# A change to a kernel

A Trainium2 kernel in raw Bass. Each change is traced through the code before it is run; then its result is given, and at the end why.

## The inputs

From the reference program:

~~~python
kernel_name = 'mk_lm_tower_d2_tok_ids512_r4_0eac89'
~~~

The reference program's inputs, by name, type and shape:

~~~text
x: int32 [8, 1024]
L0_tok_bin_embeddings: float32 [51, 128]
L0_tok_w1: float32 [1, 128]
L0_tok_b1: float32 [128]
L0_tok_w2: float32 [128, 128]
L0_tok_b2: float32 [128]
L0_attn_ln1_g: float32 [128]
L0_attn_ln1_b: float32 [128]
L0_attn_ln2_g: float32 [128]
L0_attn_ln2_b: float32 [128]
L0_attn_time_decay: float32 [128]
L0_attn_tm_q: float32 [1, 1, 128]
L0_attn_tm_k: float32 [1, 1, 128]
L0_attn_tm_v: float32 [1, 1, 128]
L0_attn_tm_g: float32 [1, 1, 128]
L0_attn_Wq: float32 [128, 128]
L0_attn_Wk: float32 [128, 128]
L0_attn_Wv: float32 [128, 128]
L0_attn_Wg: float32 [128, 128]
L0_attn_Wo: float32 [128, 128]
L0_attn_rms_scale: float32 [128]
L0_attn_W1: float32 [512, 128]
L0_attn_W2: float32 [128, 512]
L0_ffn_Wr: float32 [128, 8]
L0_ffn_W1: float32 [8, 128, 512]
L0_ffn_b1: float32 [8, 512]
L0_ffn_W2: float32 [8, 512, 128]
L0_ffn_b2: float32 [8, 128]
L1_attn_Lambda_re: float32 [128, 64]
L1_attn_Lambda_im: float32 [128, 64]
L1_attn_P: float32 [128, 64, 2]
L1_attn_B: float32 [128, 64, 2]
L1_attn_C: float32 [128, 64, 2]
L1_attn_D: float32 [128]
L1_attn_log_step: float32 [128]
L1_ffn_gate_w: float32 [4, 128]
L1_ffn_thr_w: float32 [1, 128]
L1_ffn_fc1_w: float32 [4, 128, 128]
L1_ffn_lora_A: float32 [4, 128, 16]
L1_ffn_lora_B: float32 [4, 16, 128]
L1_ffn_fc2_w: float32 [4, 128, 128]
~~~

## The kernel

This version passes the check below. Parts that the changes do not touch are left out, as marked.

~~~python
import numpy as np
import concourse.bass as bass
from concourse import mybir
from contextlib import ExitStack
F32 = mybir.dt.float32
I32 = mybir.dt.int32
U32 = mybir.dt.uint32
ALU = mybir.AluOpType
ACT = mybir.ActivationFunctionType
AX = mybir.AxisListType
P = 128
BATCH, SEQ, D = 8, 1024, 128
TILES = SEQ // P
NT = BATCH * TILES
TOK = BATCH * SEQ
HALF = 512
BINS = 51
class Steps:
    def __init__(self, eng, sem, i=0, per=0):
        self.eng, self.sem, self.base, self.per, self.n = eng, sem, i * per, per, 0
    def link(self, ins):
        ins.then_inc(self.sem, 1)
        self.n += 1
# ... lines 24 to 37 stand in the diff
        bank = self.banks[:, self.used, 0:int(np.prod(shape[1:]))]
        self.used += 1
        if len(shape) == 3:
            bank = bank.rearrange("p (a b) -> p a b", b=shape[2])
        return bank
# ... lines 43 to 48 stand in the diff
    with ExitStack() as ctx:
        m = Mem(nc, ctx, "ld", k["banks"])
        s_in, s_ps, s_cp = m.sem("in"), m.sem("turned"), m.sem("copied")
        s_id = m.sem("identity")
        raw = m.sb("raw", [P, 24, P])
        rows = [m.ps((P, P)) for i in range(2)]
# ... lines 55 to 101 left out
def embed_tokens(nc, w, k, H):
    with ExitStack() as ctx:
        m = Mem(nc, ctx, "tok", k["banks"])
# ... lines 105 to 139 left out
        NG = TOK // HALF
        with nc.Block() as block:
# ... lines 142 to 148 left out
            @block.tensor
            def _(pe):
                pe.wait_ge(s_f, 2)
                nc.tensor.transpose(pp[0][:, 0:NT], til_f[:, :], k["ident"][0:NT, 0:NT]).then_inc(s_w, 1)
                nc.tensor.transpose(pp[1][:, 0:P], w2[:, :], k["ident"][:, :]).then_inc(s_w, 1)
                pe.wait_ge(s_wc, 3)
# ... lines 155 to 161 stand in the diff
                                         start=True, stop=True).then_inc(s_h[u], 1)
                    for u in range(2):
                        pe.wait_ge(s_relu[u], i + 1)
                        pe.wait_ge(s_sub[u], i)
                        for s in range(4):
                            nc.tensor.matmul(psim[u][:, s, 0:BINS], hT[u][:, P * s:P * s + P], simw[:, :],
# ... lines 168 to 178 left out
                    for u in range(2):
                        pe.wait_ge(s_pTc[u], i + 1)
                        pe.wait_ge(s_out[u], i)
                        for s in range(2):
                            ins = nc.tensor.matmul(pe_[u][:, 2 * P * s:2 * P * s + 2 * P], pT[u][:, P * s:P * s + P], k["bins"][:, :],
                                                   start=True, stop=True, skip_group_check=True)
# ... lines 185 to 191 stand in the diff
                        nc.scalar.activation(hT[u][:, :], ph[u][:, :], ACT.Relu, bias=k["b1"]).then_inc(s_relu[u], 1)
                    for u in range(2):
                        act.wait_ge(s_sub[u], i + 1)
                        nc.scalar.activation(prob[u][:, :, 1:BINS], ex[u][:, :, 1:BINS], ACT.Exp).then_inc(s_exp[u], 1)
                    for u in range(2):
                        act.wait_ge(s_pT[u], i + 1)
# ... lines 198 to 203 left out
            def _(dve):
# ... lines 205 to 208 left out
                nc.vector.tensor_copy(til_f[:, :], til_i[:, :]).then_inc(s_f, 1)
                dve.wait_ge(s_w, 2)
                nc.vector.tensor_copy(w2T[:, :], pp[1][:, 0:P]).then_inc(s_wc, 1)
                nc.vector.tensor_scalar(live[:, :], pp[0][:, 0:NT], 0.0, None, ALU.not_equal).then_inc(s_wc, 1)
                nc.vector.tensor_scalar(dead[:, :], pp[0][:, 0:NT], 0.0, None, ALU.is_equal).then_inc(s_wc, 1)
                dve.wait_ge(s_w, 4)
# ... lines 215 to 221 stand in the diff
                        dve.wait_ge(s_exp[u], i)
                        st.link(nc.vector.tensor_reduce(mx[u][:, :], psim[u][:, :, 1:BINS], AX.X, ALU.max))
                        nc.vector.tensor_tensor(ex[u][:, :, 1:BINS], psim[u][:, :, 1:BINS], spread(mx[u][:, :], BINS - 1),
                                                ALU.subtract).then_inc(s_sub[u], 1)
                    for u in range(2):
                        dve.wait_ge(s_exp[u], i + 1)
# ... lines 228 to 234 left out
def constants(nc, m):
    k = {n: m.sb(n, [P, P]) for n in ("ident", "ones", "Wq", "Wk", "Wv", "Wg", "Wo")}
    k["banks"] = m.ctx.enter_context(nc.psum_tensor("banks", [P, 8, HALF], F32))
# ... lines 238 to 272 left out
def attention(nc, w, k, H, X2):
    with ExitStack() as ctx:
        m = Mem(nc, ctx, "at", k["banks"])
# ... lines 276 to 301 left out
        PS = k["banks"]
# ... lines 303 to 306 left out
        with nc.Block() as block:
            @block.sync
            def _(sp):
                for dst, src in ((see, "c_see"), (heads, "c_heads"), (up, "c_up"), (down, "c_down")):
                    sp.dma_start(dst[:, :], w[src]).then_inc(S["in"], 16)
                sp.wait_ge(S["in"], 64)
            @block.gpsimd
            def _(pool):
                nc.gpsimd.memset(half[:, :], 0.5).then_inc(S["ready"], 1)
# ... lines 316 to 322 stand in the diff
                    nc.gpsimd.tensor_tensor(rstd[:, :], var[:, :], k["neg_half"][:, 0:TILES], ALU.pow).then_inc(S["rstd2"], 1)
                    pool.wait_ge(S["ssv"], b + 1)
                    nc.gpsimd.tensor_tensor(root[:, :], ssv[:, :], half[:, :], ALU.pow).then_inc(S["root"], 1)
                    pool.wait_ge(S["exp"], 2 * b + 2)
                    nc.gpsimd.tensor_tensor(qk[:, :], q[:, :], kk[:, :], ALU.mult).then_inc(S["diag"], 1)
                    nc.gpsimd.tensor_tensor(kend[:, :].rearrange("p (n t) -> p n t", t=P), kk[:, :].rearrange("p (n t) -> p n t", t=P),
# ... lines 329 to 334 left out
            @block.scalar
            def _(act):
                act.wait_ge(S["lam"], 1)
                nc.scalar.activation(lnl[:, 1:2], lnl[:, 0:1], ACT.Exp).then_inc(S["lam"], 1)
                act.wait_ge(S["lam"], 3)
# ... lines 340 to 346 stand in the diff
                                             bias=k["ln1_b"], scale=k["ln1_g"]).then_inc(S["hs"], 1)
                    for j in range(4):
                        act.wait_ge(S["proj"], 4 * b + j + 1)
                        dst = (q, kk)[j // 2][:, HALF * (j % 2):HALF * (j % 2) + HALF]
                        nc.scalar.copy(dst, PS[:, j, :]).then_inc(S["proj_sb"], 1)
# ... lines 352 to 358 left out
                    nc.scalar.copy(vT[:, :], PS[:, 2:4, :].rearrange("p a b -> p (a b)")).then_inc(S["vsb"], 1)
                    act.wait_ge(S["g"], b + 1)
                    nc.scalar.activation(gT[:, :], PS[:, 4:6, :].rearrange("p a b -> p (a b)"), ACT.Tanh, scale=0.5).then_inc(S["gsb"], 1)
                    for n in range(TILES - 1):
                        act.wait_ge(S["kt"], (TILES - 1) * b + n + 1)
# ... lines 364 to 370 stand in the diff
                        for t in range(4):
                            ins = nc.tensor.transpose(PS[:, j, P * t:P * t + P], xn[:, 4 * j + t, :], k["ident"][:, :])
                        ins.then_inc(S["turned"], 1)
                    for j in range(4):
                        if j % 2 == 0:
# ... lines 376 to 465 left out
            def _(dve):
                nc.vector.memset(hs[:, 0:1], 0.0)
                st0 = Steps(dve, S["dve"])
                st0.link(nc.vector.tensor_scalar(lnl[:, 0:1], k["time_decay"], 80.0, None, ALU.min))
                nc.vector.tensor_copy(um[:, 0:1], lnl[:, 0:1]).then_inc(S["lam"], 1)
                dve.wait_ge(S["lam"], 2)
                nc.vector.tensor_scalar(lnl[:, 0:1], lnl[:, 1:2], -1.0, -1e4, ALU.mult, ALU.max).then_inc(S["lam"], 1)
# ... lines 473 to 479 stand in the diff
                    for t in range(TILES):
                        ins = nc.vector.tensor_scalar(x[:, t, :], H[:, b * TILES + t, :], mean[:, t:t + 1], rstd[:, t:t + 1], ALU.subtract, ALU.mult)
                    st.link(ins)
                    normalise_stats(nc, dve, st, lambda t: x[:, t, :], stats, mean, sqm, var).then_inc(S["var2"], 1)
                    dve.wait_ge(S["rstd2"], b + 1)
# ... lines 485 to 545 left out
EXPERTS, FF, CAP = 8, 512, 1024
NBLK = CAP // P
ROW = P + EXPERTS
def row_stats(nc, k, src, mean, rstd, tag):
    with ExitStack() as ctx:
        m = Mem(nc, ctx, tag, k["banks"])
# ... lines 552 to 554 left out
        with nc.Block() as block:
            @block.vector
            def _(dve):
                nc.vector.memset(expo[:, :], -0.5)
                with dve.Fori(0, NT // 4) as i:
# ... lines 560 to 568 left out
def mlp(nc, w, k, H, X2, mean, rstd):
    with ExitStack() as ctx:
        m = Mem(nc, ctx, "mlp", k["banks"])
        xn = [m.sb(f"xn{u}", [P, 4, P]) for u in range(2)]
        hT = [m.sb(f"hT{u}", [P, HALF]) for u in range(2)]
        hid = [m.sb(f"hid{u}", [P, 4, HALF]) for u in range(2)]
        pt = [m.ps() for u in range(2)]
        pf = [m.ps() for f in range(4)]
        po = [m.ps((P, 4, P)) for u in range(2)]
# ... lines 578 to 588 stand in the diff
                        for t in range(4):
                            n = (i * 2 + u) * 4 + t
                            ins = nc.vector.tensor_scalar(xn[u][:, t, :], X2[:, n, :], mean[:, bass.ds(n, 1)], rstd[:, bass.ds(n, 1)],
                                                          ALU.subtract, ALU.mult)
                        ins.then_inc(s_xn[u], 1)
                    for u in range(2):
                        g = bass.ds((i * 2 + u) * 4, 4)
                        st.link(nc.vector.tensor_tensor(H[:, g, :], H[:, g, :], X2[:, g, :], ALU.add))
                        dve.wait_ge(s_down[u], i + 1)
                        nc.vector.tensor_tensor(H[:, g, :], H[:, g, :], po[u][:, :, :], ALU.add).then_inc(s_out[u], 1)
# ... lines 599 to 605 stand in the diff
                        nc.scalar.activation(hT[u][:, :], pt[u][:, :], ACT.Identity, bias=k["ln2_b"], scale=k["ln2_g"]).then_inc(s_h[u], 1)
                    for u in range(2):
                        act.wait_ge(s_down[u], i)
                        for f in range(4):
                            act.wait_ge(s_up[u], 4 * i + f + 1)
# ... lines 611 to 617 stand in the diff
                        for t in range(4):
                            ins = nc.tensor.transpose(pt[u][:, P * t:P * t + P], xn[u][:, t, :], k["ident"][:, :])
                        ins.then_inc(s_turned[u], 1)
                    for u in range(2):
                        pe.wait_ge(s_h[u], i + 1)
                        for f in range(4):
# ... lines 624 to 640 left out
def moe_route(nc, w, k, H, mean, rstd, rows, acc, lists):
    with ExitStack() as ctx:
        m = Mem(nc, ctx, "rt", k["banks"])
        Wr = m.sb("Wr", [P, EXPERTS])
        before, ids, iota = m.sb("before", [P, P]), m.sb("ids", [P, 2 * NT]), m.sb("iota", [P, P])
        xn = [m.sb(f"xn{u}", [P, 4, P]) for u in range(2)]
        xT = [m.sb(f"xT{u}", [P, HALF]) for u in range(2)]
        E8 = lambda n, dt=F32: m.sb(n, [P, EXPERTS], dt)
        EN = lambda n, dt=F32: m.sb(n, [P, EXPERTS, NT], dt)
        lg, below, mask, eq, pref, tot = EN("lg"), EN("below"), EN("mask"), EN("eq"), EN("pref"), EN("tot")
        expo, prob = EN("expo"), m.sb("prob", [P, NT, EXPERTS])
# ... lines 652 to 654 left out
        mx8, dg = m.sb("mx8", [EXPERTS, 1]), m.sb("dg", [EXPERTS, EXPERTS])
# ... lines 656 to 662 left out
        pl = [m.ps((P, 4, EXPERTS)) for u in range(2)]
# ... lines 664 to 671 left out
        G = NT // 4
        rows_v = rows.rearrange("(n p) c -> p n c", p=P)
        acc_v = acc.rearrange("(n p) c -> p n c", p=P)
        with nc.Block() as block:
            @block.sync
            def _(sp):
# ... lines 678 to 684 stand in the diff
                for u in range(2):
                    sp.wait_ge(s_row[u], 16 * G // 2)
                sp.wait_ge(s_acc, 16)
# ... lines 688 to 694 stand in the diff
                        for t in range(4):
                            n = (i * 2 + u) * 4 + t
                            ins = nc.vector.tensor_scalar(xn[u][:, t, :], H[:, n, :], mean[:, bass.ds(n, 1)], rstd[:, bass.ds(n, 1)],
                                                          ALU.subtract, ALU.mult)
                        ins.then_inc(s_xn[u], 1)
                    for u in range(2):
                        dve.wait_ge(s_lg[u], i + 1)
# ... lines 702 to 708 stand in the diff
                        nc.scalar.copy(xT[u][:, :], pt[u][:, :]).then_inc(s_xT[u], 1)
# ... lines 710 to 716 stand in the diff
                        for t in range(4):
                            ins = nc.tensor.transpose(pt[u][:, P * t:P * t + P], xn[u][:, t, :], k["ident"][:, :])
                        ins.then_inc(s_turned[u], 1)
                    for u in range(2):
                        pe.wait_ge(s_xT[u], i + 1)
                        pe.wait_ge(s_lgc[u], i)
# ... lines 723 to 727 left out
        with nc.Block() as block:
            @block.tensor
            def _(pe):
                pe.wait_ge(s_dve, 1)
                nc.tensor.transpose(pa[0:EXPERTS, 0:P], mx[:, :], k["ident"][:, :]).then_inc(s_pe, 1)
                pe.wait_ge(s_dve, 3)
                nc.tensor.matmul(pb[:, 0:EXPERTS], k["ones"][0:EXPERTS, :], dg[:, :], start=True, stop=True).then_inc(s_pe, 1)
                pe.wait_ge(s_dve, 5)
                nc.tensor.matmul(pa[:, 0:EXPERTS], k["ones"][:, :], cnt[:, :], start=True, stop=True).then_inc(s_pe, 1)
                with pe.Fori(0, ROUNDS) as r:
                    pe.wait_ge(s_cnt, r + 1)
                    nc.tensor.matmul(pb[:, 0:EXPERTS], k["ones"][:, :], cnt[:, :], start=True, stop=True).then_inc(s_mask, 1)
                pe.wait_ge(s_dve2, 1)
                nc.tensor.matmul(pa[:, 0:EXPERTS], k["ones"][:, :], cnt[:, :], start=True, stop=True)
# ... lines 742 to 751 left out
            def _(dve):
# ... lines 753 to 755 left out
                st.link(nc.vector.tensor_reduce(mx8[:, :], pa[0:EXPERTS, 0:P], AX.X, ALU.max))
                st.link(nc.vector.tensor_scalar(dg[:, :], k["ident"][0:EXPERTS, 0:EXPERTS], mx8[:, 0:1], None, ALU.mult))
                dve.wait_ge(s_pe, 2)
                nc.vector.tensor_copy(mx[:, :], pb[:, 0:EXPERTS]).then_inc(s_dve3, 1)
# ... lines 760 to 764 left out
                st.link(nc.vector.reciprocal(rs[:, :], pa[:, 0:EXPERTS]))
                st.link(nc.vector.tensor_tensor(prob[:, :, :], expo[:, :, :].rearrange("p e t -> p t e"),
                                                rs[:, :].unsqueeze(1).broadcast_to([P, NT, EXPERTS]), ALU.mult))
                nc.vector.memset(lists[:, EXPERTS, :], 0)
# ... lines 769 to 771 left out
                with dve.Fori(0, ROUNDS) as r:
# ... lines 773 to 776 left out
                    s2.link(nc.vector.scalar_tensor_tensor(out=take[:, :], in0=pb[:, 0:EXPERTS], scalar=float(CAP), in1=bit[:, :],
# ... lines 778 to 787 left out
                nc.vector.tensor_scalar(need[:, :], pa[:, 0:EXPERTS], -1.0, float(CAP), ALU.mult, ALU.add)
                def ahead(within, whole):
                    st.link(nc.vector.tensor_copy(flat(tot), whole))
                    for e in range(EXPERTS):
# ... lines 792 to 807 left out
                st.link(nc.vector.tensor_copy(flat(blk), flat(blki)))
            @block.sync
            def _(sp):
                sp.wait_ge(s_dve, 7)
                sp.dma_start(rows_v[:, :, P:ROW], prob[:, :, :]).then_inc(s_in, 16)
                sp.wait_ge(s_in, 80)
# ... lines 814 to 820 stand in the diff
                    dve.wait_ge(s_list, e)
                    nc.vector.tensor_tensor(rhs[:, :, 0:8], oneb[:, :, :], spread(ids[:, 0:NT], 8), ALU.mult)
                    st.link(nc.vector.tensor_tensor(rhs[:, :, 8:16], oneb[:, :, :], spread(ids[:, NT:2 * NT], 8), ALU.mult))
                    for c in range(NT // 8):
                        dve.wait_ge(s_oused[c % 2], 4 * e + c // 2)
                        nc.vector.tensor_tensor(onep[c % 2][:, :, :], iota[:, :].unsqueeze(1).broadcast_to([P, 8, P]),
                                                spread(part[:, e, bass.ds(8 * c, 8)], P), ALU.is_equal).then_inc(s_onep[c % 2], 1)
                    dve.wait_ge(s_list, e + 1)
                    st.link(nc.vector.tensor_copy(half_id[:, :], pa[:, 0:16]))
                    st.link(nc.vector.scalar_tensor_tensor(out=lists[:, e, :], in0=half_id[:, 0:8], scalar=float(P), in1=half_id[:, 8:16],
                                                           op0=ALU.mult, op1=ALU.add))
# ... lines 832 to 838 stand in the diff
                        for t in range(8):
                            n = 8 * c + t
                            ins = nc.tensor.matmul(pa[:, 0:16], onep[c % 2][:, t, :], rhs[:, n, :], start=(n == 0), stop=(n == NT - 1))
                        if c < NT // 8 - 1:
                            ins.then_inc(s_oused[c % 2], 1)
                    ins.then_inc(s_oused[(NT // 8 - 1) % 2], 1)
                    nc.tensor.matmul(pb[0:1, 0:1], rhs[:, 0, 0:1], rhs[:, 0, 0:1], start=True, stop=True).then_inc(s_list, 1)
def moe_experts(nc, w, k, rows, acc, lists):
    with ExitStack() as ctx:
        m = Mem(nc, ctx, "ex", k["banks"])
# ... lines 849 to 852 left out
        b1r, b1 = m.sb("b1r", [EXPERTS * 4, P]), m.sb("b1", [P, EXPERTS * 4])
# ... lines 854 to 863 left out
        s_w, s_idx, s_gather, s_used, s_y, s_scatter, s_down_e = (two(n) for n in ("w", "idx", "gather", "used", "y", "scatter", "down_e"))
# ... lines 865 to 868 left out
        with nc.Block() as block:
# ... lines 870 to 873 left out
            def _(pe):
                pe.wait_ge(s_b1, 16)
                nc.tensor.transpose(pt[0][:, 0:EXPERTS * 4], b1r[:, :], k["ident"][0:EXPERTS * 4, 0:EXPERTS * 4]).then_inc(s_b1, 1)
            @block.vector
            def _(dve):
                dve.wait_ge(s_b1, 17)
                nc.vector.tensor_copy(b1[:, :], pt[0][:, 0:EXPERTS * 4]).then_inc(s_b1, 1)
# ... lines 881 to 887 stand in the diff
                        sp.dma_start(W1[u][:, :], W1_d[e].rearrange("a d f -> (a d) f")).then_inc(s_w[u], 16)
                        sp.dma_start(W2[u][:, :, :], W2_d[e].rearrange("a (f p) d -> p (a f) d", p=P)).then_inc(s_w[u], 16)
                        sp.dma_start(b2[u][:, :], w["L0_ffn_b2"][e, :]).then_inc(s_w[u], 16)
                for u in range(2):
                    sp.wait_ge(s_w[u], 48 * EXPERTS // 2)
            @block.gpsimd
            def _(pool):
# ... lines 895 to 900 left out
                for i in range(EXPERTS // 2):
                    gather(1, i)
                    for u in range(2):
# ... lines 904 to 909 left out
                            nc.gpsimd.indirect_dma_start(acc, bass.IndirectOffsetOnAxis(ap=idx[u][:, c:c + 1], axis=0), y[u][:, c, :], None,
                                                         compute_op=ALU.add).then_inc(s_scatter[u], 16)
                        if u == 0 and i < EXPERTS // 2 - 1:
                            gather(0, i + 1)
                pool.wait_ge(s_scatter[1], 16 * NBLK * EXPERTS // 2)
# ... lines 915 to 921 stand in the diff
                        dve.wait_ge(s_gather[u], 16 * NBLK * (i + 1))
                        dve.wait_ge(s_scatter[u], 16 * NBLK * i)
                        nc.vector.tensor_copy(bs[u][:, :], b1[:, bass.ds((i * 2 + u) * 4, 4)])
                        nc.vector.tensor_copy(wt[u][:, :], sel[u][:, :, bass.ds(i * 2 + (P + u), 1)].rearrange("p a b -> p (a b)")).then_inc(s_wt[u], 1)
                        dve.wait_ge(s_wt[u], i + 1)
# ... lines 927 to 931 left out
                            ins.then_inc(s_out[h], 1)
                        dve.wait_ge(s_out[1], 2 * i + u + 1)
                        nc.vector.tensor_copy(y[u][0:1, 0, 0:1], y[u][0:1, 0, 0:1]).then_inc(s_y[u], 1)
                        if u == 0:
                            dve.wait_ge(s_scatter[0], 16 * NBLK * (i + 1))
# ... lines 937 to 943 stand in the diff
                            act.wait_ge(s_up[h], 4 * (2 * i + u))
                            nc.scalar.copy(selT[h][:, :], pt[h][:, :]).then_inc(s_selT[h], 1)
                        act.wait_ge(s_wt[u], i + 1)
                        for h in range(2):
                            act.wait_ge(s_down[h], 2 * i + u)
                            for f in range(4):
                                act.wait_ge(s_up[h], 4 * (2 * i + u) + f + 1)
# ... lines 951 to 957 stand in the diff
                        pe.wait_ge(s_w[u], 48 * (i + 1))
                        for h in range(2):
                            pe.wait_ge(s_selT[h], n)
                            for t in range(4):
                                ins = nc.tensor.transpose(pt[h][:, P * t:P * t + P], sel[u][:, 4 * h + t, 0:P], k["ident"][:, :])
# ... lines 963 to 980 left out
def reload(nc, H, acc):
    with ExitStack() as ctx:
        m = Mem(nc, ctx, "rl")
# ... lines 984 to 989 left out
TAPS, LORA, FEXP = BATCH, 16, 4
def ffn(nc, w, k, H, mean, rstd, out):
    with ExitStack() as ctx:
        m = Mem(nc, ctx, "ff", k["banks"])
# ... lines 994 to 1018 left out
        G = NT // 4
# ... lines 1020 to 1052 left out
                    r = slice(LORA * e, LORA * e + LORA)
                    nc.vector.tensor_copy(spreadM[e][:, r], pt[1][:, r])
                    nc.vector.tensor_copy(spreadM[e][:, ER + LORA * e:ER + LORA * e + LORA], pt[1][:, r]).then_inc(s_tc, 1)
                dve.wait_ge(s_t, 2)
                nc.vector.tensor_copy(M[0:ER, 0:D], po[0][0:ER, 0, :])
                nc.vector.tensor_copy(M[ER:2 * ER, D:2 * D], po[0][ER:2 * ER, 0, :]).then_inc(s_tc, 1)
# ... lines 1059 to 1065 stand in the diff
                        for t in range(4):
                            n = (i * 2 + u) * 4 + t
                            ins = nc.vector.tensor_scalar(xn[u][:, t, :], H[:, n, :], mean[:, bass.ds(n, 1)], rstd[:, bass.ds(n, 1)],
                                                          ALU.subtract, ALU.mult)
                        ins.then_inc(s_xn[u], 1)
                    for u in range(2):
# ... lines 1072 to 1089 left out
                        nc.vector.tensor_tensor(wl[u][:, :, :].rearrange("p t (e r) -> p t e r", e=FEXP), wl[u][:, :, :].rearrange("p t (e r) -> p t e r", e=FEXP),
                                                ex[u][:, :, :].unsqueeze(3).broadcast_to([P, 4, FEXP, LORA]), ALU.mult).then_inc(s_wl[u], 1)
                    for u in range(2):
                        dve.wait_ge(s_o[u], i + 1)
                        dve.wait_ge(s_store[u], 16 * i)
                        nc.vector.tensor_tensor(yo[u][:, :, :], H[:, bass.ds((i * 2 + u) * 4, 4), :], po[u][:, :, :], ALU.add).then_inc(s_y[u], 1)
# ... lines 1096 to 1102 stand in the diff
                        nc.scalar.copy(xT[u][:, :], pt[u][:, :]).then_inc(s_xT[u], 1)
                    for u in range(2):
                        for e in range(FEXP):
                            act.wait_ge(s_fc1[u], FEXP * i + e + 1)
                            nc.scalar.activation(hid[u][:, e, :], pf[e % 2][:, :], ACT.Relu).then_inc(s_hid[u], 1)
                    for u in range(2):
                        act.wait_ge(s_lowc[u], i + 1)
                        act.wait_ge(s_wl[u], i)
                        nc.scalar.activation(ex[u][:, :, :], lg[u][:, :, 0:FEXP], ACT.Exp)
                        nc.scalar.activation(sg[u][:, :], lg[u][:, :, FEXP:FEXP + 1].rearrange("p a b -> p (a b)"), ACT.Tanh, scale=0.5).then_inc(s_exp[u], 1)
                    for u in range(2):
                        act.wait_ge(s_wlt[u], i + 1)
# ... lines 1115 to 1121 stand in the diff
                        for t in range(4):
                            ins = nc.tensor.transpose(pt[u][:, P * t:P * t + P], xn[u][:, t, :], k["ident"][:, :])
                        ins.then_inc(s_turned[u], 1)
                    for u in range(2):
                        pe.wait_ge(s_xT[u], i + 1)
                        for e in range(FEXP):
# ... lines 1128 to 1149 left out
                        ins.then_inc(s_wlt[u], 1)
                    for u in range(2):
                        pe.wait_ge(s_wlT[u], i + 1)
                        pe.wait_ge(s_y[u], i)
                        for t in range(2):
                            ins = nc.tensor.matmul(po[u][:, 2 * t:2 * t + 2, :].rearrange("p a b -> p (a b)"), wlT[u][:, P * t:P * t + P], M[:, :], start=True, stop=True, skip_group_check=True)
# ... lines 1156 to 1162 stand in the diff
                for u in range(2):
                    sp.wait_ge(s_store[u], 16 * G // 2)
MODES = 64
LQ = SEQ // 2 // P
NF = 8
COMPLEX = range(2, NF)
# ... lines 1169 to 1217 left out
def ssm_kernel(nc, w, k, Kt):
    with ExitStack() as ctx:
        m = Mem(nc, ctx, "sk", k["banks"])
# ... lines 1221 to 1248 left out
        with nc.Block() as block:
# ... lines 1250 to 1263 left out
            def _(pe):
# ... lines 1265 to 1272 left out
                    for c in range(2):
                        n = 2 + 2 * j + c
                        ins = nc.tensor.transpose(pb[:, 64 * n:64 * n + 64], r3[:, j, c::2], I64)
                ins.then_inc(s_pe, 1)
                pe.wait_ge(s_k, 1)
                for a in range(2):
# ... lines 1279 to 1285 stand in the diff
                        for q in range(LQ):
                            ins = nc.tensor.matmul(ps[u][:, q, :], R[u][:, P * q:P * q + P], W2[:, i * 2 + u, :, :].rearrange("p a b -> p (a b)"),
                                                   start=True, stop=True, skip_group_check=True)
                        ins.then_inc(s_S[u], 1)
                pe.wait_ge(s_k, 4)
                for t in range(4):
# ... lines 1292 to 1295 left out
                        ins = nc.tensor.matmul(dst, ksin[:, q, c], PQ[:, q, 1, :], start=False, stop=(q == 3), skip_group_check=True)
                        if q == 1:
                            nc.tensor.matmul(dst, alt[:, :], p512[:, :], start=False, stop=True, skip_group_check=True)
                ins.then_inc(s_pe, 1)
            @block.scalar
            def _(act):
# ... lines 1302 to 1308 stand in the diff
                    for u in range(2):
                        act.wait_ge(s_S[u], i + 1)
                        nc.scalar.copy(SS[:, :, i * 2 + u, :], ps[u][:, :, :]).then_inc(s_Sc[u], 1)
            @block.vector
            def _(dve):
                st = Steps(dve, s_dve)
# ... lines 1315 to 1357 left out
                times(3, 2, mr, mi, True)
                dve.wait_ge(s_in, 16 * 13)
                nc.vector.tensor_copy(t1[:, 0, 0:1], t2[:, 0, 0:1]).then_inc(s_k, 1)
                nc.vector.tensor_copy(t1[:, 0, 1:2], t2[:, 0, 0:1]).then_inc(s_k, 1)
                for a in range(2):
# ... lines 1363 to 1369 stand in the diff
                    for u in range(2):
                        dve.wait_ge(s_den[u], i + 1)
                        dve.wait_ge(s_S[u], i)
                        nc.vector.reciprocal(R[u][:, :], sqr[u][:, :]).then_inc(s_R[u], 1)
                for u in range(2):
# ... lines 1375 to 1423 left out
def ssm_convolve(nc, w, k, H, mean, rstd, Kt):
    with ExitStack() as ctx:
        m = Mem(nc, ctx, "sc", k["banks"])
        at, NM = matrix_at()
        fwd, inv = m.sb("fwd", [P, NM, P]), m.sb("inv", [P, NM, P])
        NB = 2
        W_ = NB * P
        xu = m.sb("xu", [P, 4, 2, NB, P])
# ... lines 1432 to 1435 left out
        T1 = [m.sb(f"T1{u}", [P, 2, NB, P]) for u in range(2)]
        T2 = [m.sb(f"T2{u}", [P, 2, NB, P]) for u in range(2)]
# ... lines 1438 to 1442 left out
        s_y, s_tile, s_used, s_z, s_zc, s_h, s_prod, s_t, s_zs, s_pool = (m.sem(n) for n in ("y", "tile", "used", "z", "zc", "h", "prod", "t", "zs", "pool"))
# ... lines 1444 to 1471 left out
        with nc.Block() as block:
# ... lines 1473 to 1477 left out
            @block.tensor
            def _(pe):
                pe.wait_ge(s_in, 32)
                pe.wait_ge(s_kf, 1)
                for c in range(NF):
# ... lines 1483 to 1489 stand in the diff
                            pe.wait_ge(s_used, NF * i + c - 3)
                        forward(c, lambda p_: pf[c % 4][:, W_ * p_:W_ * p_ + W_], NB).then_inc(s_tile, 1)
                    pe.wait_ge(s_prod, NF * i + NF)
                    for j, (cs_, kind) in enumerate(results):
                        if j >= 4:
# ... lines 1495 to 1499 left out
                            for c in cs_:
                                for src, mat in (((0, 0), (1, 1)), ((0, 2), (1, 0)))[kind]:
                                    ins = nc.tensor.matmul(pz[j % 4][:, W_ * h:W_ * h + W_], inv[:, at[c, h] + mat, :], YF[:, c, src, :],
                                                           start=(n == 0), stop=(n == 2 * len(cs_) - 1), skip_group_check=True)
                                    n += 1
# ... lines 1505 to 1518 stand in the diff
                        o = lambda p_: YF[:, c, p_, :].rearrange("p (b h) -> p b h", b=NB)
                        nc.gpsimd.tensor_tensor(o(0), T1[u][:, 0], T2[u][:, 1], SUB)
                        nc.gpsimd.tensor_tensor(o(1), T1[u][:, 1], T2[u][:, 0], ADD).then_inc(s_prod, 1)
            @block.vector
            def _(dve):
# ... lines 1524 to 1531 left out
                    if c:
                        nc.vector.tensor_copy(KA[:, c, 1, :], src(0))
                        ins = nc.vector.tensor_copy(KB[:, c, :], src(1))
                    else:
                        ins = nc.vector.tensor_scalar(KB[:, c, :], src(1), dc[:, 0:1], None, MUL)
                st.link(ins)
# ... lines 1538 to 1544 stand in the diff
                            n = (i * NB + b) * TILES + t
                            ins = nc.vector.tensor_scalar(xu[:, t // 2, t % 2, b, :], H[:, n, :], mean[:, bass.ds(n, 1)], rstd[:, bass.ds(n, 1)], SUB, MUL)
                    s2.link(ins)
                    dve.wait_ge(s_tile, NF * i)
                    split(lambda j: xu[:, j].rearrange("p w b h -> p (w b h)"), NB, s2).then_inc(s_y, 1)
                    for c in range(NF):
# ... lines 1551 to 1556 left out
                        src = pf[c % 4][:, :].rearrange("p (c b h) -> p c b h", c=2, b=NB)
                        TT(T1[u][:, :, :, :], src, KA[:, c, :, :].unsqueeze(2).broadcast_to([P, 2, NB, P]), MUL)
                        TT(T2[u][:, :, :, :], src, KB[:, c, :].unsqueeze(1).unsqueeze(1).broadcast_to([P, 2, NB, P]), MUL).then_inc(s_used, 1)
# ... lines 1560 to 1578 left out
                    for j, y in enumerate((z0, r1, z4, i1)):
                        for b in range(NB):
                            dst = H[:, bass.ds((i * NB + b) * TILES + 2 * j, 2), :]
                            ins = TT(dst, dst, y.rearrange("p (w b h) -> p w b h", w=2, b=NB)[:, :, b, :], ADD)
                    ins.then_inc(s_h, 1)
                    dve.wait_ge(s_h, i + 1)
                    s2.close()
# ... lines 1586 to 1591 stand in the diff
        m = Mem(nc, ctx, "all")
        k = constants(nc, m)
        H = m.sb("H", [P, NT, D])
        mean, rstd = m.sb("mean", [P, NT]), m.sb("rstd", [P, NT])
        load_constants(nc, w, k)
        embed_tokens(nc, w, k, H)
        with ExitStack() as ctx2:
            X2 = Mem(nc, ctx2, "x2").sb("X2", [P, NT, D])
            attention(nc, w, k, H, X2)
            row_stats(nc, k, X2, mean, rstd, "st_mlp")
            mlp(nc, w, k, H, X2, mean, rstd)
        row_stats(nc, k, H, mean, rstd, "st_moe")
        with ExitStack() as ctx2:
            lists = Mem(nc, ctx2, "moe").sb("lists", [P, EXPERTS + 1, NBLK], I32)
            moe_route(nc, w, k, H, mean, rstd, rows, acc, lists)
            moe_experts(nc, w, k, rows, acc, lists)
        reload(nc, H, acc)
        row_stats(nc, k, H, mean, rstd, "st_ssm")
# ... lines 1610 to 1615 left out
def kernel(**inputs):
# ... lines 1617 to 1626 left out
    out = nc.dram_tensor("out_0", (BATCH, SEQ, D), F32, kind="ExternalOutput").ap()
# ... lines 1628 to 1630 left out
~~~

## The check

Each version is built for the chip and then run in the instruction-level simulator with its race detector on. The run must end, and the outputs must be finite and agree with the reference within bounds. A version can fail by a data race, a semaphore race, a deadlock, NaN or inf, wrong values, a read of memory that it has not written, or a refusal by the build. The simulator fills memory that was never written with NaN and refuses most reads of bytes that still belong to an earlier tile. The race detector takes semaphore waits and drains, with what follows from them, as order. Queue order serves between TensorE's matmuls and transposes, except in the row-tile case below; on another engine it does not order a compute instruction's write after an earlier compute instruction's read, whatever the distance. It also counts as data races, when nothing orders them, two engines on one PSUM bank and 32-partition quadrant, reads included; two matmuls from different row tiles of one tiling mode into one bank and quadrant; and two Pool instructions in which different Q7 cores both read or both write the same 16 partitions, the cores being counted from each operand's start partition. A wait on an engine's compute instruction covers its earlier compute instructions. Most reads of SBUF or PSUM bytes last written under another tensor's name are refused, padding included.

## Change 1, to the kernel above

~~~diff
--- before.py
+++ after.py
@@ -24,14 +24,11 @@
         self.eng.wait_ge(self.sem, self.base + self.n)
     def close(self):
         assert self.n == self.per, (self.n, self.per)
+USED = []
 class Mem:
     def __init__(self, nc, ctx, tag, banks=None):
         self.nc, self.ctx, self.tag, self.banks, self.used, self.sems = nc, ctx, tag, banks, 0, []
-        ctx.callback(self.clear)
-    def clear(self):
-        if self.sems:
-            self.nc.clear_and_free_semaphores(self.sems)
-            self.nc.all_engine_barrier()
+        ctx.callback(USED.extend, self.sems)
     def sb(self, name, shape, dt=F32):
         return self.ctx.enter_context(self.nc.sbuf_tensor(f"{self.tag}_{name}", shape, dt))
     def ps(self, shape=(P, HALF)):
@@ -43,6 +40,13 @@
     def sem(self, name):
         self.sems.append(self.nc.alloc_semaphore(f"{self.tag}_{name}"))
         return self.sems[-1]
+def reset_used(nc):
+    nc.clear_and_free_semaphores(USED)
+    USED.clear()
+def passes(eng, n):
+    yield 0
+    with eng.Fori(1, n) as i:
+        yield i
 def spread(ap, n):
     return ap.unsqueeze(2).broadcast_to([ap.shape[0], ap.shape[1], n])
 def load_constants(nc, w, k):
@@ -155,7 +159,7 @@
                 nc.tensor.matmul(ph[0][:, 0:BINS], w2T[:, :], k["binsT"][:, :], start=True, stop=True).then_inc(s_w, 1)
                 nc.tensor.matmul(ph[1][0:1, 0:BINS], b2[:, :], k["binsT"][:, :], start=True, stop=True).then_inc(s_w, 1)
                 pe.wait_ge(s_wc, 7)
-                with pe.Fori(0, NG // 2) as i:
+                for i in passes(pe, NG // 2):
                     for u in range(2):
                         pe.wait_ge(s_relu[u], i)
                         nc.tensor.matmul(ph[u][:, :], w1[:, :], tok_f[0:1, bass.ds((i * 2 + u) * HALF, HALF)],
@@ -185,7 +189,7 @@
                         ins.then_inc(s_emb[u], 1)
             @block.scalar
             def _(act):
-                with act.Fori(0, NG // 2) as i:
+                for i in passes(act, NG // 2):
                     for u in range(2):
                         act.wait_ge(s_h[u], i + 1)
                         act.wait_ge(s_sim[u], i)
@@ -215,7 +219,7 @@
                 nc.vector.tensor_copy(simw[:, :], ph[0][:, 0:BINS]).then_inc(s_wc, 1)
                 nc.vector.tensor_copy(simb[:, :], ph[1][0:1, 0:BINS]).then_inc(s_wc, 1)
                 dve.wait_ge(s_wc, 7)
-                with dve.Fori(0, NG // 2) as i:
+                for i in passes(dve, NG // 2):
                     st = Steps(dve, s_dve, i, 8)
                     for u in range(2):
                         dve.wait_ge(s_sim[u], i + 1)
@@ -316,7 +320,7 @@
                 nc.gpsimd.memset(ktl[:, :, :], 0.0).then_inc(S["ready"], 1)
                 pool.wait_ge(S["ready"], 2)
                 pool.wait_ge(S["lam"], 4)
-                with pool.Fori(0, BATCH) as b:
+                for b in passes(pool, BATCH):
                     pool.wait_ge(S["var"], b + 1)
                     nc.gpsimd.tensor_tensor(rstd[:, :], var[:, :], k["neg_half"][:, 0:TILES], ALU.pow).then_inc(S["rstd"], 1)
                     pool.wait_ge(S["var2"], b + 1)
@@ -340,7 +344,7 @@
                 act.wait_ge(S["in"], 64)
                 nc.scalar.activation(pw[:, :], up[:, :], ACT.Exp, scale=lnl[:, 0:1])
                 nc.scalar.activation(rpw[:, :], down[:, :], ACT.Exp, scale=lnl[:, 0:1]).then_inc(S["lam"], 1)
-                with act.Fori(0, BATCH) as b:
+                for b in passes(act, BATCH):
                     for j in range(2):
                         act.wait_ge(S["turned"], 2 * b + j + 1)
                         nc.scalar.activation(hs[:, 1 + HALF * j:1 + HALF * j + HALF], PS[:, j, :], ACT.Identity,
@@ -364,7 +368,7 @@
                         nc.scalar.copy(kendT[:, :], PS[:, 6, 0:P]).then_inc(S["ktsb"], 1)
             @block.tensor
             def _(pe):
-                with pe.Fori(0, BATCH) as b:
+                for b in passes(pe, BATCH):
                     pe.wait_ge(S["xn"], b + 1)
                     pe.wait_ge(S["x2"], 2 * b)
                     for j in range(2):
@@ -473,7 +477,7 @@
                 dve.wait_ge(S["lam"], 4)
                 dve.wait_ge(S["in"], 64)
                 dve.wait_ge(S["ready"], 2)
-                with dve.Fori(0, BATCH) as b:
+                for b in passes(dve, BATCH):
                     st = Steps(dve, S["pool"], b, PER_AT)
                     normalise_stats(nc, dve, st, lambda t: H[:, b * TILES + t, :], stats, mean, sqm, var).then_inc(S["var"], 1)
                     dve.wait_ge(S["rstd"], b + 1)
@@ -578,11 +582,12 @@
         two = lambda n: [m.sem(f"{n}{u}") for u in range(2)]
         s_xn, s_turned, s_h, s_up, s_gelu, s_down, s_out = (two(n) for n in ("xn", "turned", "h", "up", "gelu", "down", "out"))
         s_dve = m.sem("dve")
+        reset_used(nc)
         G = NT // 4
         with nc.Block() as block:
             @block.vector
             def _(dve):
-                with dve.Fori(0, G // 2) as i:
+                for i in passes(dve, G // 2):
                     st = Steps(dve, s_dve, i, 2)
                     for u in range(2):
                         dve.wait_ge(s_turned[u], i)
@@ -599,7 +604,7 @@
                     st.close()
             @block.scalar
             def _(act):
-                with act.Fori(0, G // 2) as i:
+                for i in passes(act, G // 2):
                     for u in range(2):
                         act.wait_ge(s_turned[u], i + 1)
                         act.wait_ge(s_up[u], 4 * i)
@@ -611,7 +616,7 @@
                             nc.scalar.activation(hid[u][:, f, :], pf[f][:, :], ACT.Gelu).then_inc(s_gelu[u], 1)
             @block.tensor
             def _(pe):
-                with pe.Fori(0, G // 2) as i:
+                for i in passes(pe, G // 2):
                     for u in range(2):
                         pe.wait_ge(s_xn[u], i + 1)
                         pe.wait_ge(s_h[u], i)
@@ -678,7 +683,7 @@
                 for dst, src in ((Wr, "L0_ffn_Wr"), (before, "c_before"), (ids, "c_ids"), (iota, "c_iota")):
                     sp.dma_start(dst[:, :], w[src]).then_inc(s_in, 16)
                 sp.dma_start(acc_v, H[:, :, :]).then_inc(s_acc, 16)
-                with sp.Fori(0, G // 2) as i:
+                for i in passes(sp, G // 2):
                     for u in range(2):
                         sp.wait_ge(s_xn[u], i + 1)
                         sp.dma_start(rows_v[:, bass.ds((i * 2 + u) * 4, 4), 0:P], xn[u][:, :, :]).then_inc(s_row[u], 16)
@@ -688,7 +693,7 @@
                 sp.wait_ge(s_in, 64)
             @block.vector
             def _(dve):
-                with dve.Fori(0, G // 2) as i:
+                for i in passes(dve, G // 2):
                     for u in range(2):
                         dve.wait_ge(s_turned[u], i)
                         dve.wait_ge(s_row[u], 16 * i)
@@ -702,7 +707,7 @@
                         nc.vector.tensor_copy(lg[:, :, bass.ds((i * 2 + u) * 4, 4)], pl[u][:, :, :].rearrange("p t e -> p e t")).then_inc(s_lgc[u], 1)
             @block.scalar
             def _(act):
-                with act.Fori(0, G // 2) as i:
+                for i in passes(act, G // 2):
                     for u in range(2):
                         act.wait_ge(s_turned[u], i + 1)
                         act.wait_ge(s_lg[u], i)
@@ -710,7 +715,7 @@
             @block.tensor
             def _(pe):
                 pe.wait_ge(s_in, 64)
-                with pe.Fori(0, G // 2) as i:
+                for i in passes(pe, G // 2):
                     for u in range(2):
                         pe.wait_ge(s_xn[u], i + 1)
                         pe.wait_ge(s_xT[u], i)
@@ -814,7 +819,7 @@
         with nc.Block() as block:
             @block.vector
             def _(dve):
-                with dve.Fori(0, EXPERTS) as e:
+                for e in passes(dve, EXPERTS):
                     st = Steps(dve, s_dve4, e, 4)
                     st.link(nc.vector.tensor_tensor(oneb[:, :, :], iota[:, 0:8].unsqueeze(1).broadcast_to([P, NT, 8]),
                                                     spread(blk[:, e, :], 8), ALU.is_equal))
@@ -832,7 +837,7 @@
                     st.close()
             @block.tensor
             def _(pe):
-                with pe.Fori(0, EXPERTS) as e:
+                for e in passes(pe, EXPERTS):
                     pe.wait_ge(s_dve4, 4 * e + 2)
                     for c in range(NT // 8):
                         pe.wait_ge(s_onep[c % 2], 4 * e + c // 2 + 1)
@@ -881,7 +886,7 @@
         with nc.Block() as block:
             @block.sync
             def _(sp):
-                with sp.Fori(0, EXPERTS // 2) as i:
+                for i in passes(sp, EXPERTS // 2):
                     for u in range(2):
                         e = bass.ds(i * 2 + u, 1)
                         sp.wait_ge(s_down_e[u], i)
@@ -915,7 +920,7 @@
             @block.vector
             def _(dve):
                 nc.vector.tensor_copy(idx[0][:, :], lists[:, 0, :]).then_inc(s_idx[0], 1)
-                with dve.Fori(0, EXPERTS // 2) as i:
+                for i in passes(dve, EXPERTS // 2):
                     dve.wait_ge(s_scatter[1], 16 * NBLK * i)
                     nc.vector.tensor_copy(idx[1][:, :], lists[:, i * 2 + 1, :]).then_inc(s_idx[1], 1)
                     for u in range(2):
@@ -937,7 +942,7 @@
                             nc.vector.tensor_copy(idx[0][:, :], lists[:, NEXT(i), :]).then_inc(s_idx[0], 1)
             @block.scalar
             def _(act):
-                with act.Fori(0, EXPERTS // 2) as i:
+                for i in passes(act, EXPERTS // 2):
                     for u in range(2):
                         for h in range(2):
                             act.wait_ge(s_turned[h], 2 * i + u + 1)
@@ -951,7 +956,7 @@
                                 nc.scalar.activation(hid[h][:, f, :], pf[f][:, :], ACT.Gelu, bias=bs[u][:, f:f + 1]).then_inc(s_gelu[h], 1)
             @block.tensor
             def _(pe):
-                with pe.Fori(0, EXPERTS // 2) as i:
+                for i in passes(pe, EXPERTS // 2):
                     for u in range(2):
                         n = 2 * i + u
                         pe.wait_ge(s_gather[u], 16 * NBLK * (i + 1))
@@ -1059,7 +1064,7 @@
         with nc.Block() as block:
             @block.vector
             def _(dve):
-                with dve.Fori(0, G // 2) as i:
+                for i in passes(dve, G // 2):
                     st = Steps(dve, s_dve, i, 24)
                     for u in range(2):
                         dve.wait_ge(s_turned[u], i)
@@ -1096,7 +1101,7 @@
                     st.close()
             @block.scalar
             def _(act):
-                with act.Fori(0, G // 2) as i:
+                for i in passes(act, G // 2):
                     for u in range(2):
                         act.wait_ge(s_turned[u], i + 1)
                         act.wait_ge(s_low[u], i)
@@ -1115,7 +1120,7 @@
                         nc.scalar.copy(wlT[u][:, :], pt[u][:, 0:2 * P]).then_inc(s_wlT[u], 1)
             @block.tensor
             def _(pe):
-                with pe.Fori(0, G // 2) as i:
+                for i in passes(pe, G // 2):
                     for u in range(2):
                         pe.wait_ge(s_xn[u], i + 1)
                         pe.wait_ge(s_wlT[u], i)
@@ -1156,7 +1161,7 @@
                         ins.then_inc(s_o[u], 1)
             @block.sync
             def _(sp):
-                with sp.Fori(0, G // 2) as i:
+                for i in passes(sp, G // 2):
                     for u in range(2):
                         sp.wait_ge(s_y[u], i + 1)
                         sp.dma_start(out_v[:, bass.ds((i * 2 + u) * 4, 4), :], yo[u][:, :, :]).then_inc(s_store[u], 16)
@@ -1279,7 +1284,7 @@
                     ins = nc.tensor.matmul(pa[0:1, 64 * a:64 * a + 64], halves[:, 2 + a:3 + a], WW[:, 2, 0, 0, :], start=True, stop=True, skip_group_check=True)
                 ins.then_inc(s_pe, 1)
                 pe.wait_ge(s_k, 3)
-                with pe.Fori(0, 32) as i:
+                for i in passes(pe, 32):
                     for u in range(2):
                         pe.wait_ge(s_R[u], i + 1)
                         pe.wait_ge(s_Sc[u], i)
@@ -1302,7 +1307,7 @@
                 act.wait_ge(s_dve, 1)
                 nc.scalar.activation(rsT[:, :], rsT[:, :], ACT.Exp).then_inc(s_act, 1)
                 act.wait_ge(s_k, 2)
-                with act.Fori(0, 32) as i:
+                for i in passes(act, 32):
                     for u in range(2):
                         act.wait_ge(s_den[u], i)
                         nc.scalar.activation(sqr[u][:, :], tau2[:, :], ACT.Square, bias=mr[:, bass.ds(i * 2 + u, 1)]).then_inc(s_sqr[u], 1)
@@ -1363,7 +1368,7 @@
                     ins = nc.vector.tensor_scalar(W2[:, :, a, :], WW[:, :, :, :, :].rearrange("p k v c n -> p n (k v c)"), halves[:, a:a + 1], None, MUL)
                 dve.wait_ge(s_pe, 3)
                 nc.vector.tensor_copy(p512[:, :], pa[0:1, 0:P]).then_inc(s_k, 1)
-                with dve.Fori(0, 32) as i:
+                for i in passes(dve, 32):
                     for u in range(2):
                         dve.wait_ge(s_sqr[u], i + 1)
                         nc.vector.tensor_scalar(sqr[u][:, :], sqr[u][:, :], q2[:, bass.ds(i * 2 + u, 1)], None, ALU.add).then_inc(s_den[u], 1)
@@ -1483,7 +1488,7 @@
                     ins = forward(c, lambda p_: pf[c // 2][:, P * (2 * (c % 2) + p_):P * (2 * (c % 2) + p_) + P], 1)
                 ins.then_inc(s_f, 1)
                 pe.wait_ge(s_kc, 1)
-                with pe.Fori(0, BATCH // NB) as i:
+                for i in passes(pe, BATCH // NB):
                     pe.wait_ge(s_y, i + 1)
                     for c in range(NF):
                         if c >= 4:
@@ -1505,14 +1510,14 @@
                         ins.then_inc(s_z, 1)
             @block.scalar
             def _(act):
-                with act.Fori(0, BATCH // NB) as i:
+                for i in passes(act, BATCH // NB):
                     act.wait_ge(s_h, i)
                     for j in range(8):
                         act.wait_ge(s_z, 8 * i + j + 1)
                         nc.scalar.copy(Z[j][:, :], pz[j % 4][:, :]).then_inc(s_zc, 1)
             @block.gpsimd
             def _(pool):
-                with pool.Fori(0, BATCH // NB) as i:
+                for i in passes(pool, BATCH // NB):
                     for c in range(NF):
                         pool.wait_ge(s_used, NF * i + c + 1)
                         u = c % 2
@@ -1538,7 +1543,7 @@
                 st.link(nc.vector.tensor_scalar(KA[:, 0, 1, :], KA[:, 0, 0, :], dc[:, 0:1], None, MUL))
                 nc.vector.tensor_copy(KA[0:1, 0, 1, :], pf[0][0:1, P:2 * P]).then_inc(s_kc, 1)
                 dve.wait_ge(s_kc, 1)
-                with dve.Fori(0, BATCH // NB) as i:
+                for i in passes(dve, BATCH // NB):
                     s2 = Steps(dve, s_dve2, i, 5)
                     for b in range(NB):
                         for t in range(TILES):
@@ -1586,6 +1591,7 @@
 def tables():
     return {**attention_tables(), **moe_tables(), **ssm_tables()}
 def tower(nc, w, out):
+    USED.clear()
     rows = nc.dram_tensor("rows", (TOK, ROW), F32).ap()
     acc = nc.dram_tensor("acc", (TOK, D), F32).ap()
     with ExitStack() as ctx:
~~~

### Trace

1. Hunks, in order.
- `Mem`: the exit callback changes from clear, free and `all_engine_barrier` to `USED.extend(self.sems)`.
- New `reset_used` and `passes`.
- `embed_tokens`: the tensor, scalar and vector loops use `passes`, NG//2 = 8 trips.
- `attention`: Pool, scalar, tensor and vector loops, 8 trips.
- `mlp`: `reset_used(nc)` after its semaphores are allocated; three loops, 8 trips.
- `moe_route`: sync, vector, scalar and tensor loops of 8; the list-building pair, 8 trips.
- `moe_experts`: four loops, 4 trips.
- `ffn`: four loops, 8 trips.
- `ssm_kernel`: three loops, 32 trips.
- `ssm_convolve`: four loops, 4 trips.
- `tower`: `USED.clear()` first.
No buffer shape, bank or dtype changes.

2. `passes` by hand, n = 8. The first `next` yields Python 0, so the body is emitted once with constants. The second `next` enters `eng.Fori(1, 8)` and yields the register value, so the body is emitted inside the loop. The third leaves the `with` and ends the generator. The trips are 0, then 1..7: eight in all. With n = 4 they are 0, 1..3; with n = 32 they are 0, 1..31. Every n exceeds 1, so no loop is empty. The body is wholly emitted between the yield and the next resume, so it lies inside the loop.

3. Do semaphore counts meet across engines? In `mlp`, trip 0: DVE `wait_ge(s_turned[u], 0)` passes and `s_xn[u]` becomes 1. PE waits `s_xn[u] >= 1`, `s_h[u] >= 0`, and `s_turned[u]` becomes 1. ACT waits `s_turned >= 1`, `s_up >= 0`, then for f = 0..3 `s_up >= 1..4`. Trip 1, the first register trip: DVE waits `s_turned >= 1`, ACT `s_up >= 4`, then 5..8. Trip 4: DVE 4, ACT 16, then 17..20. Trip 7: DVE 7, ACT 28, then 29..32. These equal the old `Fori(0, 8)` values.

4. `Steps(dve, s_dve, i, 2)`: at i = 0 the base is int 0, waits 1 and 2; at trip 1 the base is 2. `close` compares only `n` with `per`; each emission creates a new `Steps`, so `n` starts at 0 both times. The assert holds in both copies.

5. Is a constant 0 legal as an index or slice? `bass.ds((0 * 2 + u) * 4, 4)` is a static slice of four. `H[:, b * TILES + t, :]` with an integer drops the middle dimension and gives [P, 128], matching `x[:, t, :]`. `W2[:, i * 2 + u, :, :]` leaves three dimensions for `"p a b -> p (a b)"`. `W1_d[e]` has `e = bass.ds(0, 1)`, which keeps axis a. `lists[:, e, :]`, `blk[:, e, :]` and `part[:, e, bass.ds(8*c, 8)]` give the rank needed by their operations. `sel[u][:, :, bass.ds(P + u, 1)]` reads column 128 or 129 of 136. The Pool loop of `moe_experts` already uses `range`. `NEXT(i)` is defined in left-out lines.

6. Could a constant wait become negative? Printed forms at i = 0 are `NF * i + c - 3` under `if c >= 4`, hence 1..4, and `4 * e + c // 2`, hence 0..3. Others are 0 or more. A `wait_ge` with constant 0 is an ordinary already-satisfied wait. Left-out lines 1551 to 1556 cannot be judged here.

7. The callback: `ctx.callback(USED.extend, self.sems)` passes the list object, empty then and filled by `sem`. At exit `extend` reads its final contents. `USED.clear()` mutates the same global list, so the bound method stays good. The callback runs last in each stack, where the old one did.

8. What did the removed barrier hold? Two things: the clear before any reuse of the number, and one function's work before the next's. Without frees, `tok`, `at` and `st_mlp` receive fresh numbers, so no clear concerns them. For data, `attention` overlays SBUF of `embed_tokens`. What orders ACT or PE reads in the old function before new writes? The old callback cleared right after `nc.Block()` ended, with no printed barrier before that clear; for that clear to be ordered with the waits of other engines, the block exit (or the clear call) must join them. The printed lines do not separate these two. The Block construct as a join of its engine programs fits, and all functions shown put their work in Blocks. A residual risk stays.

9. DMA at function ends. `moe_route` waits `s_row[u] >= 16 * G // 2` = 128 and `s_acc >= 16`. `moe_experts` waits `s_w[u] >= 48 * 8 // 2` = 192 and `s_scatter[1]` at 16*8*8//2 = 512. `ffn` waits `s_store[u] >= 128`. The Trainium skill says that the full increment means the data landed, so these are complete before the block ends, with no help from the removed barrier.

10. `reset_used` in `mlp`. At this point `USED` holds `ld`, `tok`, `at`, `st_mlp`; the block of `row_stats` has ended. The `mlp` semaphores were allocated before the free, so their numbers are disjoint from the cleared ones. Could a clear hit an `mlp` increment? Disjoint numbers close it. The first possible reuse is `row_stats(..., "st_moe")`, after the whole `mlp` Block, whose exit stands between the clear and the reuse. That is why no barrier directly follows.

11. Does the semaphore supply last? The Trainium skill gives 256 per core. Before the reset: `ld` 4, `tok` and `at` 77, `st_mlp` a few, `mlp` 7*2 + 1 = 15; about 100. Afterwards nothing is freed: `mlp` 15, `moe_route` near 28, `moe_experts` near 30, `ssm_kernel` near 16, `ssm_convolve` near 17, `ffn` near 34, three `row_stats` and `reload` near 15; about 155. Exact totals are in left-out lines, but there is room unless much is reserved.

12. Stale values: each `Mem` gets a never-used number or one cleared in step 10, so thresholds start from 0. Values left at the end have no later reader in this run. Names carry distinct tags (`st_mlp`, `st_moe`, `st_ssm`), so no visible clash.

13. Weighing. Loop peeling reproduces every trip value. The riskiest access is the next function's first write over SBUF freed without the old barrier, which the exit of `with nc.Block() as block:` orders; the second is reuse of cleared numbers, closed by the `mlp` Block lying between. Semaphore exhaustion is the remaining build risk. The forecast is a pass.

Verdict before the run: it passes the check (chance of passing: 82 in 100).

### Result

The version passed the check.

## Why change 1 passed

A near version failed with a semaphore race:

~~~text
SemaphoreRace: DVE (I-2548) increments semaphore 100:st_mlp_stats from 0 to 1 but is not ordered after Pool (I-2493), which cleared it: on hardware the increment may land before that and be discarded.
~~~

From that version to this one:

~~~diff
--- before.py
+++ after.py
@@ -28,5 +28,6 @@
 class Mem:
     def __init__(self, nc, ctx, tag, banks=None):
-        self.nc, self.ctx, self.tag, self.banks, self.used = nc, ctx, tag, banks, 0
+        self.nc, self.ctx, self.tag, self.banks, self.used, self.sems = nc, ctx, tag, banks, 0, []
+        ctx.callback(USED.extend, self.sems)
     def sb(self, name, shape, dt=F32):
         return self.ctx.enter_context(self.nc.sbuf_tensor(f"{self.tag}_{name}", shape, dt))
@@ -38,6 +39,9 @@
         return bank
     def sem(self, name):
-        USED.append(self.nc.alloc_semaphore(f"{self.tag}_{name}"))
-        return USED[-1]
+        self.sems.append(self.nc.alloc_semaphore(f"{self.tag}_{name}"))
+        return self.sems[-1]
+def reset_used(nc):
+    nc.clear_and_free_semaphores(USED)
+    USED.clear()
 def passes(eng, n):
     yield 0
@@ -579,4 +583,5 @@
         s_xn, s_turned, s_h, s_up, s_gelu, s_down, s_out = (two(n) for n in ("xn", "turned", "h", "up", "gelu", "down", "out"))
         s_dve = m.sem("dve")
+        reset_used(nc)
         G = NT // 4
         with nc.Block() as block:
@@ -1587,4 +1592,5 @@
     return {**attention_tables(), **moe_tables(), **ssm_tables()}
 def tower(nc, w, out):
+    USED.clear()
     rows = nc.dram_tensor("rows", (TOK, ROW), F32).ap()
     acc = nc.dram_tensor("acc", (TOK, D), F32).ap()
@@ -1599,6 +1605,4 @@
             X2 = Mem(nc, ctx2, "x2").sb("X2", [P, NT, D])
             attention(nc, w, k, H, X2)
-            nc.clear_and_free_semaphores(USED)
-            USED.clear()
             row_stats(nc, k, X2, mean, rstd, "st_mlp")
             mlp(nc, w, k, H, X2, mean, rstd)
~~~

The clear needs an ordering before any engine increments a reused number. The near version ran `nc.clear_and_free_semaphores(USED)` directly before `row_stats(nc, k, X2, mean, rstd, "st_mlp")`. The allocator gave a freed number out again: the message names it `100:st_mlp_stats`, and reports that DVE (I-2548) increments it without being ordered after Pool (I-2493), which cleared it. Nothing stood between them, since the old `all_engine_barrier()` after each clear was gone.

This version calls `reset_used(nc)` inside `mlp`, after `s_dve = m.sem("dve")`. The semaphores of `mlp` are therefore allocated while the old numbers are still taken. They also stay out of `USED`, because `self.sems` is added only when the stack exits, through `ctx.callback(USED.extend, self.sems)`. So no increment in the `mlp` Block touches a cleared number. The first printed reuse is `row_stats(nc, k, H, mean, rstd, "st_moe")`, after that Block has ended. That the exit of a Block joins the engines, Pool included, while its entry does not, is inferred from the two runs; no printed line shows it.

The deciding rule, an increment must be ordered after the clear or may be discarded, comes from the message.

On a chip. No chip run of this version is shown, and a pass in the simulator leaves that open.

The trace in hindsight. The forecast was right. Step 10 decided it: mlp's numbers are disjoint from the cleared ones, and the mlp Block lies before the first reuse. Step 8 left open whether the Block exit or the clear call joins the engines; the near message shows that the clear does not order later increments on another engine, so the pass rests on the Block exit, likely a join. Step 11 rested on left-out lines for its totals; the successful build settles that the supply sufficed. Step 6 left lines 1551 to 1556 open and step 5 left `NEXT(i)` open; the pass settles both for this check.

To carry over. When barriers after semaphore clears are removed, find for each cleared number its next owner's first increment and name the join between the clear and it. Check also that the clearing list holds no semaphore already allocated for the block that follows.
